# A change to a kernel

A Trainium2 kernel in Tile for eight cores. Each change is traced through the code before it is run; then its result is given, and at the end why.

## The inputs

From the reference program:

~~~python
kernel_name = 'mk_decoder_postln_d1_seqx_r8_bb0b5a'
~~~

The reference program's inputs, by name, type and shape, before any split over the cores:

~~~text
x: bfloat16 [16, 128, 128]
ctx_1024: bfloat16 [16, 128, 128]
L0_attn_Wq: bfloat16 [128, 128]
L0_attn_bq: bfloat16 [128]
L0_attn_Wk: bfloat16 [128, 128]
L0_attn_bk: bfloat16 [128]
L0_attn_Wv: bfloat16 [128, 128]
L0_attn_bv: bfloat16 [128]
L0_attn_Wo: bfloat16 [128, 128]
L0_attn_bo: bfloat16 [128]
L0_attn_Weq: bfloat16 [128, 128]
L0_attn_beq: bfloat16 [128]
L0_attn_Wek: bfloat16 [128, 128]
L0_attn_bek: bfloat16 [128]
L0_attn_amp_w: bfloat16 [16, 128]
L0_attn_amp_b: bfloat16 [16]
L0_attn_ph_w: bfloat16 [16, 128]
L0_attn_ph_b: bfloat16 [16]
L0_attn_mix_w: bfloat16 [16, 8, 8]
L0_attn_mix_b: bfloat16 [16, 8]
L0_attn_ln_g: bfloat16 [128]
L0_attn_ln_b: bfloat16 [128]
L0_xattn_Wq: bfloat16 [128, 128]
L0_xattn_bq: bfloat16 [128]
L0_xattn_Wk: bfloat16 [128, 128]
L0_xattn_bk: bfloat16 [128]
L0_xattn_Wv: bfloat16 [128, 128]
L0_xattn_bv: bfloat16 [128]
L0_xattn_Wo: bfloat16 [128, 128]
L0_xattn_bo: bfloat16 [128]
L0_ffn_gate_w: bfloat16 [16, 128]
L0_ffn_w1: bfloat16 [16, 128, 64]
L0_ffn_w3: bfloat16 [16, 128, 64]
L0_ffn_w2: bfloat16 [16, 64, 128]
~~~

## The kernel

This version passes the check below.

~~~python
from contextlib import ExitStack
import ml_dtypes
import numpy as np
from concourse import mybir
from concourse.libnrt import PhysicalAddress, get_dma_mask_from_physical, logical_to_physical_core_id
BF = mybir.dt.bfloat16
FH = mybir.dt.float16
F32 = mybir.dt.float32
I32 = mybir.dt.int32
ALU = mybir.AluOpType
AF = mybir.ActivationFunctionType
ET = mybir.EngineType
P = 128
H = 16
HD = 8
ISC = float(1.0 / np.sqrt(8.0))
RHI = 1e25
RT = float(np.sqrt(128.0))
R130 = float(np.sqrt(128.0 / 130.0))
def input_shard_spec():
    s = (("core_a", "core_b", "hbm"), None, None)
    return {"x": s, "ctx_1024": s}
def _tables():
    p = np.arange(P)
    mask4 = ((p[:, None] % 32) // 8 == np.arange(4)[None, :]).astype(np.float32)
    blk = ((p[:, None] // 8) == np.arange(H)[None, :]).astype(np.float32)
    sel = np.zeros((P, 8, P), np.float32)
    for a in range(8):
        for q in range(P):
            sel[2 * a + q // 64, a, q] = 1.0
    pos = 2 * (p % 64) + p // 64
    dec = 0.5 * np.exp(-0.1 * np.abs(pos[:, None] - pos[None, :]).astype(np.float32))
    bf = ml_dtypes.bfloat16
    return np.concatenate([mask4, blk], axis=1).astype(bf), sel.reshape(P, 1024).astype(bf), dec.astype(np.float32)
def _eps_cols():
    e = np.sqrt(64e-5)
    a = np.float16(e)
    return float(a), float(np.float16(e - float(a)))
def kernel(tc, ins, outs):
    nc = tc.nc
    out = outs[0]
    V, S, G, T = nc.vector, nc.scalar, nc.gpsimd, nc.tensor
    tb_np, sel_np, dec_np = _tables()
    tb_d = nc.inline_tensor(tb_np, name="c_tb")
    sel_d = nc.inline_tensor(sel_np, name="c_sel")
    dec_d = nc.inline_tensor(dec_np, name="c_dec")
    with (
        tc.sbuf_pool(name="const", bufs=1) as cp,
        tc.sbuf_pool(name="work", bufs=1) as wp,
        tc.sbuf_pool(name="exps", bufs=8) as ep,
        tc.psum_pool(name="sc", bufs=4) as scp,
        tc.psum_pool(name="mm", bufs=4) as mp,
        tc.manual_schedule(),
        ExitStack() as stack,
    ):
        def row(ap):
            return ap.rearrange("(o p) -> o p", o=1)
        def col(ap):
            return ap.rearrange("(p o) -> p o", o=1)
        A = lambda k: ins["L0_attn_" + k]
        X = lambda k: ins["L0_xattn_" + k]
        def load(eng, name, shape, src, dt=BF):
            t = cp.tile(shape, dt, name=name)
            eng.dma_start(out=t[:], in_=src)
            return t
        S.preload_act_table_set("silu_and_others")
        br = cp.tile([P, 160], BF, name="br")
        V.memset(br[:], 0.0)
        ones = cp.tile([P, 256], BF, name="ones")
        V.memset(ones[:], 1.0)
        apb = br[:, 0:32]
        xvrow = br[:, 32:160]
        sp, gp = nc.sync, nc.gpsimd
        x_sb = load(sp, "x_sb", [P, 2, P], ins["x"][:, :, :].rearrange("b t d -> t b d"))
        ident = cp.tile([P, P], BF, name="ident")
        G.memset(ident[:], 1.0)
        G.affine_select(out=ident[:], in_=ident[:], pattern=[[-1, P]], compare_op=ALU.is_equal, fill=0.0, base=0, channel_multiplier=1)
        Weq = load(gp, "Weq", [P, P], A("Weq")[:, :])
        tb = load(gp, "tb", [P, 20], tb_d[:, :])
        Wek = load(sp, "Wek", [P, P], A("Wek")[:, :])
        beq = load(gp, "beq", [P, 1], col(A("beq")[:]))
        bek = load(gp, "bek", [P, 1], col(A("bek")[:]))
        Wk = load(sp, "Wk", [P, P], A("Wk")[:, :])
        Wq = load(sp, "Wq", [P, P], A("Wq")[:, :])
        apw = cp.tile([32, P], BF, name="apw")
        sp.dma_start(out=apw[0:16, :], in_=A("amp_w")[:, :])
        sp.dma_start(out=apw[16:32, :], in_=A("ph_w")[:, :])
        gp.dma_start(out=apb[0:1, 0:16], in_=row(A("amp_b")[:]))
        gp.dma_start(out=apb[0:1, 16:32], in_=row(A("ph_b")[:]))
        bqc = load(gp, "bqc", [P, 1], col(A("bq")[:]))
        mixn = load(sp, "mixn", [P, HD], A("mix_w").rearrange("h o d -> (h o) d"))
        dec = load(sp, "dec", [P, P], dec_d[:, :], F32)
        Wv = load(sp, "Wv", [P, P], A("Wv")[:, :])
        rv = cp.tile([P, 256], BF, name="rv")
        bd = cp.tile([P, H, HD], BF, name="bd")
        G.tensor_tensor(bd[:], mixn[:].unsqueeze(1).to_broadcast([P, H, HD]), tb[:, 4:20].unsqueeze(2).to_broadcast([P, H, HD]), ALU.mult)
        G.tensor_copy(rv[:, 0:P], ident[:])
        bvc = load(gp, "bvc", [P, 1], col(A("bv")[:]))
        mbc = load(gp, "mbc", [P, 1], A("mix_b")[:, :].rearrange("h (d o) -> (h d) o", o=1))
        Wo = load(sp, "Wo", [P, P], A("Wo")[:, :])
        c_sb = load(sp, "c_sb", [P, 2, P], ins["ctx_1024"][:, :, :].rearrange("b t d -> t b d"))
        xWk = load(sp, "xWk", [P, P], X("Wk")[:, :])
        xWv = load(sp, "xWv", [P, P], X("Wv")[:, :])
        lnb = load(sp, "lnb", [P, P], row(A("ln_b")[:]).to_broadcast([P, P]))
        lng = load(sp, "lng", [P, P], row(A("ln_g")[:]).to_broadcast([P, P]))
        xWq = load(sp, "xWq", [P, P], X("Wq")[:, :])
        xWo = load(sp, "xWo", [P, P], X("Wo")[:, :])
        gw = load(sp, "gw", [16, P], ins["L0_ffn_gate_w"][:, :])
        boc = load(sp, "boc", [P, 1], col(A("bo")[:]))
        xbqc = load(sp, "xbqc", [P, 1], col(X("bq")[:]))
        sp.dma_start(out=xvrow[0:1, :], in_=row(X("bv")[:]))
        xboc = load(sp, "xboc", [P, 1], col(X("bo")[:]))
        w2 = load(sp, "w2", [P, 8, P], ins["L0_ffn_w2"][:, :, :].rearrange("(a e) i o -> (e i) a o", e=2))
        sel = load(sp, "sel", [P, 8, P], sel_d[:, :].rearrange("e (a q) -> e a q", a=8))
        w1 = load(sp, "w1", [P, 16, 64], ins["L0_ffn_w1"][:, :, :].rearrange("e h i -> h e i"))
        w3 = load(sp, "w3", [P, 16, 64], ins["L0_ffn_w3"][:, :, :].rearrange("e h i -> h e i"))
        pid = cp.tile([P, P], BF, name="pid")
        V.tensor_copy(pid[:].rearrange("p (s t) -> p s t", s=2), ident[:].rearrange("p (t s) -> p s t", s=2))
        nhz = cp.tile([P, 2], F32, name="nhz")
        V.memset(nhz[:, 0:1], -0.5)
        V.memset(nhz[:, 1:2], 0.0)
        nhalf = nhz[:, 0:1]
        vaug = wp.tile([P, 2, H, 9], FH, name="vaug")
        V.memset(vaug[:, :, :, 8:9], 1.0)
        v2aug = wp.tile([P, 2, H, 9], FH, name="v2aug")
        V.memset(v2aug[:, :, :, 8:9], 1.0)
        ea, eb = _eps_cols()
        epsc = cp.tile([P, 2], FH, name="epsc")
        V.memset(epsc[:], 0.0)
        for r, e in ((0, ea), (32, eb)):
            V.memset(epsc[r : r + 1, 0:1], e)
            V.memset(epsc[r : r + 1, 1:2], -e)
        em = [wp.tile([P, P], BF, name=f"em{b}") for b in range(2)]
        for b in range(2):
            V.memset(em[b][:], 0.0)
        every = wp.tile([64, 2, 8, 256], BF, name="every")
        FILL = {"s0": 2, "s1": 8, "x10": 15, "x11": 1, "c0": 2, "c1": 2, "x20": 2, "x21": 1, "ctx1": 6, "gpt1": 6, "q20": 4, "q21": 3}
        def warm(ap, n):
            for _ in range(n):
                T.matmul(ap, lhsT=ones[:, 0:P], rhs=ones[:, 0:P], start=True, stop=True, skip_group_check=True)
        def warmt(ap, n):
            idn = identh if ap.dtype == FH else ident
            for _ in range(n):
                T.transpose(ap, idn[:], idn[:])
        def tps(srcs, name="ps_t", dt=BF, idn=None):
            ps = mp.tile([P, len(srcs), P], dt, name=name, tag="mm")
            for i, s in enumerate(srcs):
                T.transpose(ps[:, i, : s.shape[0]], s, ident[: s.shape[0], : s.shape[0]])
            return ps
        def flat(t):
            return t.rearrange("p a b -> p (a b)")
        identh = cp.tile([P, P], FH, name="identh")
        V.tensor_copy(identh[:], ident[:])
        cen = cp.tile([P, P], BF, name="cen")
        V.tensor_scalar(cen[:], ident[:], -1.0 / P, None, ALU.add)
        cenh = cp.tile([P, P], FH, name="cenh")
        V.tensor_scalar(cenh[:], ident[:], -1.0 / P, None, ALU.add)
        xT = cp.tile([P, 2, P], BF, name="xT")
        xTf = flat(xT[:])
        psx = mp.tile([P, 2, P], F32, name="psx", tag="mm")
        warm(psx[:, 0, :], 16)
        for b in range(2):
            T.matmul(psx[:, b, :], lhsT=x_sb[:, b, :], rhs=pid[:], start=True, stop=True)
        V.tensor_copy(xT[:], psx[:])
        wA = cp.tile([P, 2, P], BF, name="wA")
        peq = scp.tile([P, 256], F32, name="peq", tag="sc")
        pek = scp.tile([P, 256], F32, name="pek", tag="sc")
        ps = mp.tile([P, 2, P], BF, name="ps_t", tag="mm")
        T.transpose(ps[:, 0, :], Wek[:], ident[:])
        warm(peq[:, 0:P], 3)
        T.transpose(ps[:, 1, :], Weq[:], ident[:])
        S.copy(wA[:], ps[:])
        maskrep = cp.tile([P, 4, P], FH, name="maskrep")
        V.tensor_copy(maskrep[:], tb[:, 0:4].unsqueeze(2).to_broadcast([P, 4, P]))
        warm(peq[:, 0:P], 5)
        for i, t in ((1, peq), (0, pek)):
            T.matmul(t[:], lhsT=wA[:, i, :], rhs=xTf, start=True, stop=True, skip_group_check=True)
        ekT = wp.tile([P, 256], FH, name="ekT")
        eqT = wp.tile([P, 256], FH, name="eqT")
        qT = wp.tile([P, 256], FH, name="qT")
        kT = wp.tile([P, 256], FH, name="kT")
        eqm = [wp.tile([P, 4, P], FH, name=f"eqm{b}") for b in range(2)]
        qm = [wp.tile([P, 4, P], FH, name=f"qm{b}") for b in range(2)]
        q2m = [wp.tile([P, 4, P], FH, name=f"q2m{b}") for b in range(2)]
        def masked(eng, dst, src):
            eng.tensor_tensor(dst[:], src.unsqueeze(1).to_broadcast([P, 4, P]), maskrep[:], ALU.mult)
        S.activation(eqT[:], peq[:], AF.Identity, bias=beq[:])
        wA2 = cp.tile([P, 2, P], BF, name="wA2")
        ps = tps([Wk[:], Wq[:]])
        S.activation(ekT[:], pek[:], AF.Identity, bias=bek[:])
        S.copy(wA2[:], ps[:])
        masked(V, eqm[0], eqT[:, 0:P])
        ps = tps([apw[:]])
        apT = cp.tile([P, 32], BF, name="apT")
        S.copy(apT[:], ps[:, 0, 0:32])
        pk_ = mp.tile([P, 256], F32, name="pk_", tag="mm")
        pq_ = mp.tile([P, 256], F32, name="pq_", tag="mm")
        mmp = [mp, "mm"]
        sct = {}
        ctxt = {}
        def hslice(j):
            return slice(32 * j, 32 * j + 32)
        def E(b, j):
            sc = scp.tile([P, 4, P], F32, name="sc", tag="sc")
            sct[b, j] = sc
            T.matmul(sc[:], lhsT=ekT[hslice(j), b * P : b * P + P], rhs=eqm[b][hslice(j)], start=True, stop=False, skip_group_check=True)
        def M(b, j):
            sc = sct[b, j]
            V.tensor_tensor(sc[:], sc[:], dec[:].unsqueeze(1).to_broadcast([P, 4, P]), ALU.mult)
        exs = {}
        def SM(b, j):
            sc = sct[b, j]
            T.matmul(sc[:], lhsT=kT[hslice(j), b * P : b * P + P], rhs=qm[b][hslice(j)], start=False, stop=True, skip_group_check=True)
        def EX(b, j):
            ex = ep.tile([P, 4, P], BF, name="ex")
            exs[b, j] = ex
            S.activation(ex[:], sct[b, j][:], AF.Exp, scale=ISC)
        def AVn(b):
            ctxt[b] = mmp[0].tile([P, H, 9], F32, name="ctx", tag=mmp[1])
        def AV(b, j, va):
            for h in range(4):
                T.matmul(ctxt[b][:, 4 * j + h, :], lhsT=exs[b, j][:, h, :], rhs=va[:, b, 4 * j + h, :], start=True, stop=True)
        def CS(b, js=range(4)):
            for j in js:
                sc = scp.tile([P, 4, P], F32, name="sc", tag="sc")
                T.matmul(sc[:], lhsT=k2T[hslice(j), b * P : b * P + P], rhs=q2m[b][hslice(j)], start=True, stop=True, skip_group_check=True)
                sct[b, j] = sc
        def CX(b, j):
            ex = ep.tile([P, 4, P], BF, name="ex")
            exs[b, j] = ex
            S.activation(ex[:], sct[b, j][:], AF.Exp, scale=ISC)
        rall = wp.tile([P, 4, H], F32, name="rall")
        t12 = wp.tile([P, 2, 2, H, HD], F32, name="t12")
        D = {}
        def n1(b, slot, name):
            ctx = ctxt[b]
            r = rall[:, slot, :]
            V.reciprocal(r, ctx[:, :, 8:9].rearrange("p h o -> p (h o)"))
            cn = wp.tile([P, H, HD], FH, name="cn_" + name)
            V.tensor_tensor(cn[:], ctx[:, :, 0:8], r.unsqueeze(2).to_broadcast([P, H, HD]), ALU.mult)
            D["cn", name] = cn
        def nT(name):
            pt = mmp[0].tile([P, P], FH, name="pt", tag=mmp[1])
            if mmp[1] == "mm":
                warmt(pt[:], FILL.get(name, 0))
            T.transpose(pt[:], D["cn", name][:].rearrange("p h d -> p (h d)"), identh[:])
            D["pt", name] = pt
        def n2(name, eng=None):
            ct = wp.tile([P, P], FH, name="ct_" + name)
            (S.copy if eng is S else V.tensor_copy)(ct[:], D["pt", name][:])
            D["ct", name] = ct
        def opre(name, res_l, res_r, bc, pool=None, tag=None):
            po = (pool or mmp[0]).tile([P, 130], F32, name="po", tag=tag or mmp[1])
            T.matmul(po[:, 128:130], lhsT=ones[:, 0:P], rhs=epsc[:], start=True, stop=True, skip_group_check=True)
            T.matmul(po[:, 0:P], lhsT=res_l, rhs=res_r, start=True, stop=False, skip_group_check=True)
            T.matmul(po[:, 0:P], lhsT=bc[:].to_broadcast([P, P]), rhs=cen[:], start=False, stop=False, skip_group_check=True)
            D["po", name] = po
        def opr(name, wo):
            T.matmul(D["po", name][:, 0:P], lhsT=D["ct", name][:], rhs=wo, start=False, stop=True, skip_group_check=True)
        def rstd(name):
            po = D["po", name]
            junk = wp.tile([P, 130], BF, name="jk_" + name)
            ss = wp.tile([P, 1], F32, name="ss_" + name)
            S.activation(junk[:], po[:], AF.Square, accum_out=ss[:])
            rs = wp.tile([P, 1], F32, name="rs_" + name)
            G.tensor_tensor(rs[:], ss[:], nhalf, ALU.pow)
            D["rs", name] = rs
        def rstd2(name, ks=range(3)):
            if 0 in ks:
                st = D["st", name] = wp.tile([P, 6], F32, name="st_" + name)
                V.bn_stats(st[:], D["po", name][:])
            if 1 in ks:
                mv = D["mv", name] = wp.tile([P, 2], F32, name="mv_" + name)
                V.bn_aggr(mv[:], D["st", name][:])
            if 2 in ks:
                rs = D["rs", name] = wp.tile([P, 1], F32, name="rs_" + name)
                G.tensor_tensor(rs[:], D["mv", name][:, 1:2], nhalf, ALU.pow)
        x1T = wp.tile([P, 2, P], FH, name="x1T")
        x2T = wp.tile([P, 2, P], FH, name="x2T")
        res = wp.tile([P, 2, P], BF, name="res")
        def z1(b):
            z = wp.tile([P, P], F32, name=f"z{b}")
            V.tensor_tensor(z[:], D["po", f"s{b}"][:, 0:P], lngs[:], ALU.mult)
            D["z", b] = z
        def z2(b):
            z = D["z", b]
            V.scalar_tensor_tensor(z[:], z[:], D["rs", f"s{b}"][:], xb[:, b, :], ALU.mult, ALU.add)
        def z3(b):
            st = wp.tile([P, 6], F32, name=f"st{b}")
            V.bn_stats(st[:], D["z", b][:])
            D["st", b] = st
        def z4(b):
            mv = wp.tile([P, 2], F32, name=f"mv{b}")
            V.bn_aggr(mv[:], D["st", b][:])
            D["mv", b] = mv
        def z5(b):
            r2 = wp.tile([P, 1], F32, name=f"r2{b}")
            ve = wp.tile([P, 1], F32, name=f"ve{b}")
            V.tensor_scalar(ve[:], D["mv", b][:, 1:2], 1e-5, None, ALU.add)
            G.tensor_tensor(r2[:], ve[:], nhalf, ALU.pow)
            D["r2", b] = r2
        def x1n(b):
            x1 = wp.tile([P, P], FH, name=f"x1{b}")
            V.tensor_scalar(x1[:], D["z", b][:], D["mv", b][:, 0:1], D["r2", b][:], ALU.subtract, ALU.mult)
            pt = mmp[0].tile([P, P], FH, name="pt", tag=mmp[1])
            if mmp[1] == "mm":
                warmt(pt[:], FILL.get(f"x1{b}", 0))
            T.transpose(pt[:], x1[:], identh[:])
            D["pt", f"x1{b}"] = pt
        def x1t(b):
            V.tensor_copy(x1T[:, b, :], D["pt", f"x1{b}"][:])
            pq2 = mmp[0].tile([P, P], F32, name="pq2", tag=mmp[1])
            if mmp[1] == "mm":
                warm(pq2[:], FILL.get(f"q2{b}", 0))
            T.matmul(pq2[:], lhsT=xWqT[:], rhs=x1T[:, b, :], start=True, stop=True)
            D["pq2", b] = pq2
        def q2(b):
            V.scalar_tensor_tensor(q2m[b][:], D["pq2", b][:].unsqueeze(1).to_broadcast([P, 4, P]), xbqc[:], maskrep[:], ALU.add, ALU.mult)
        def x2n(b):
            x2 = wp.tile([P, P], FH, name=f"x2{b}")
            V.tensor_scalar(x2[:], D["po", f"c{b}"][:, 0:P], D["rs", f"c{b}"][:], R130, ALU.mult, ALU.mult)
            pt = mmp[0].tile([P, P], FH, name="pt", tag=mmp[1])
            if mmp[1] == "mm":
                warmt(pt[:], FILL.get(f"x2{b}", 0))
            T.transpose(pt[:], x2[:], identh[:])
            D["pt", f"x2{b}"] = pt
        def x2t(b):
            V.tensor_copy(x2T[:, b, :], D["pt", f"x2{b}"][:])
        def g1(b):
            pl = mmp[0].tile([P, 16], F32, name="pl", tag=mmp[1])
            T.matmul(pl[:], lhsT=x2T[:, b, :], rhs=gwT[:], start=True, stop=True)
            m8 = wp.tile([P, 8], F32, name=f"m8{b}")
            V.max(m8[:], pl[:])
            t = wp.tile([P, 16], F32, name=f"t{b}")
            S.activation(t[:], pl[:], AF.Tanh, scale=-1.0, bias=m8[:, 0:1])
            D["g", b] = (pl, m8, t)
        def g2(b, k):
            pl, m8, t = D["g", b]
            if k == 0:
                D["dn", b] = wp.tile([P, 16], F32, name=f"dn{b}")
                D["ev", b] = wp.tile([P, 16], F32, name=f"ev{b}")
                D["sm", b] = wp.tile([P, 1], F32, name=f"sm{b}")
            dn, ev, sm = D["dn", b], D["ev", b], D["sm", b]
            if k == 0:
                V.tensor_scalar(dn[:], t[:], 1.0, None, ALU.add)
            elif k == 1:
                V.reciprocal(dn[:], dn[:])
            elif k == 2:
                V.scalar_tensor_tensor(dn[:], t[:], 1.0, dn[:], ALU.subtract, ALU.mult)
            elif k == 3:
                V.scalar_tensor_tensor(ev[:], pl[:], m8[:, 3:4], dn[:], ALU.is_ge, ALU.mult, accum_out=sm[:])
            elif k == 4:
                V.reciprocal(sm[:], sm[:])
            else:
                V.tensor_scalar(em[b][:, 0:16], ev[:], sm[:], None, ALU.mult)
        def g3a(b):
            pt = mmp[0].tile([P, P], BF, name="pt", tag=mmp[1])
            if mmp[1] == "mm":
                warmt(pt[:], FILL.get(f"gpt{b}", 0))
            T.transpose(pt[:], em[b][:], ident[:])
            D["gpt", b] = pt
        def g3b(b):
            scT = wp.tile([P, P], BF, name=f"scT{b}")
            V.tensor_copy(scT[:], D["gpt", b][:])
            D["scT", b] = scT
        def gu(b, c, n):
            t = scp.tile([P, 4, P], F32, name=n, tag="sc")
            D[n, b, c] = t
            w = w1 if n == "g" else w3
            for k in range(4):
                a = 4 * c + k
                T.matmul(t[:, k, :], lhsT=w[:, 2 * a : 2 * a + 2, :].rearrange("p e i -> p (e i)"), rhs=x2T[:, b, :], start=True, stop=True)
        def silu(b, c):
            sg = wp.tile([P, 4, P], BF, name=f"sg{b}{c}")
            S.activation(sg[:], D["g", b, c][:], AF.Silu)
            D["sg", b, c] = sg
        def uev(b, c):
            ue = wp.tile([P, 4, P], BF, name=f"ue{b}{c}")
            S.copy(ue[:], D["u", b, c][:])
            D["ue", b, c] = ue
        def mulu(b, c, eng=V):
            sg = D["sg", b, c]
            u = D["ue", b, c] if ("ue", b, c) in D else D["u", b, c]
            eng.tensor_tensor(sg[:], sg[:], u[:], ALU.mult)
        def pbm(b, c):
            pb = mmp[0].tile([P, 4, P], F32, name="pb", tag=mmp[1])
            for k in range(4):
                T.matmul(pb[:, k, :], lhsT=sel[:, 4 * c + k, :], rhs=D["scT", b][:], start=True, stop=True)
            D["pb", b, c] = pb
        def actm(b, c):
            act = wp.tile([P, 4, P], BF, name=f"act{b}{c}")
            V.tensor_tensor(act[:], D["sg", b, c][:], D["pb", b, c][:], ALU.mult)
            D["act", b, c] = act
        def fpre(b, po=None):
            po = po or mmp[0].tile([P, 130], F32, name="po", tag=mmp[1])
            T.matmul(po[:, 128:130], lhsT=ones[:, 0:P], rhs=epsc[:], start=True, stop=True, skip_group_check=True)
            T.matmul(po[:, 0:P], lhsT=x2T[:, b, :], rhs=cenh[:], start=True, stop=False, skip_group_check=True)
            D["po", f"f{b}"] = po
        def w2m(b, c):
            po = D["po", f"f{b}"]
            for k in range(4):
                T.matmul(po[:, 0:P], lhsT=D["act", b, c][:, k, :], rhs=w2c[:, 4 * c + k, :], start=False, stop=c == 1 and k == 3, skip_group_check=True)
        def fin(b):
            V.tensor_scalar(res[:, b, :], D["po", f"f{b}"][:, 0:P], D["rs", f"f{b}"][:], RT, ALU.mult, ALU.mult)
        def send(b):
            recv = cc.sems[b]
            for arm in tc.SwitchCoreId([ET.Pool], n=128):
                rank = arm.logical % 8
                base = arm.logical - rank
                phys = [logical_to_physical_core_id(base + r, arm.node_id_4, trn_type="TRN2") for r in range(8)]
                masks = [get_dma_mask_from_physical(p, phys[0]) for p in phys]
                pa = PhysicalAddress.from_phys(phys[0])
                for i in range(2):
                    cc.remote_dma(every[:, b, rank, i * P : i * P + P], res[64 * i : 64 * i + 64, b, :], remote_sem=recv,
                                  pid=pa.pnc, routing_id=pa.rid, dma_engine_mask=masks[rank])
                if rank == 0:
                    cc.wait_inc(recv, 2 * sum(bin(m).count("1") for m in masks), acquire=[every[:]])
            ov = out[:, :, :].rearrange("(r b) (p s) d -> b p r (s d)", b=2, s=2)
            st = (nc.scalar if b else nc.sync).dma_start(out=ov[b], in_=every[:, b])
            if b == 1:
                tc.declare_no_dep(st.ins, D["store"], reason="the two stores write disjoint rows of out")
            D["store"] = st.ins
        def guard():
            ok = wp.tile([P, 64], BF, name="ok")
            lo = wp.tile([P, 64], BF, name="lo")
            rf = rall[:].rearrange("p s h -> p (s h)")
            G.tensor_scalar(lo[:], rf, 1e-30, None, ALU.is_ge)
            G.tensor_scalar(ok[:], rf, RHI, None, ALU.is_le)
            G.tensor_tensor(ok[:], ok[:], lo[:], ALU.mult)
            D["ok"] = ok
        def guard2():
            pc = mp.tile([1, 64], F32, name="pc", tag="mm")
            T.matmul(pc[:], lhsT=ones[:, 0:1], rhs=D["ok"][:], start=True, stop=True)
            jk = wp.tile([1, 64], F32, name="jk_ok")
            fl = wp.tile([1, 1], F32, name="fl")
            S.activation(jk[:], pc[:], AF.Copy, accum_out=fl[:])
            D["fl"] = fl
        def softq(b, j, sc, ctx, va):
            mx = wp.tile([P, 4], F32, name="mx")
            V.tensor_reduce(mx[:], sc[:], mybir.AxisListType.X, ALU.max)
            V.tensor_scalar(mx[:], mx[:], -ISC, None, ALU.mult)
            ex = ep.tile([P, 4, P], BF, name="ex")
            for m in range(4):
                S.activation(ex[:, m, :], sc[:, m, :], AF.Exp, scale=ISC, bias=mx[:, m : m + 1])
            tp = scp.tile([P, 4, P], BF, name="tp", tag="sc")
            for m in range(4):
                T.transpose(tp[:, m, :], ex[:, m, :], ident[:])
            ext = ep.tile([P, 4, P], BF, name="ex")
            V.tensor_copy(ext[:], tp[:])
            for m in range(4):
                T.matmul(ctx[:, 4 * j + m, :], lhsT=ext[:, m, :], rhs=va[:, b, 4 * j + m, :], start=True, stop=True)
        def slow():
            mmp[0], mmp[1] = scp, "sc"
            S.preload_act_table_set("exp_and_others")
            km1 = wp.tile([P, 4, P], FH, name="km1")
            km2 = wp.tile([P, 4, P], FH, name="km2")
            q2T = wp.tile([P, P], FH, name="q2T")
            for b in range(2):
                bs = slice(b * P, b * P + P)
                ctx = flat(D["pb", 1, b][:])[:, 0:144].rearrange("p (h d) -> p h d", d=9)
                ctxt[b] = ctx
                masked(V, km1, ekT[:, bs])
                masked(V, km2, kT[:, bs])
                for j in range(4):
                    sc = scp.tile([P, 4, P], F32, name="sc", tag="sc")
                    T.matmul(sc[:], lhsT=eqT[hslice(j), bs], rhs=km1[hslice(j)], start=True, stop=False, skip_group_check=True)
                    V.tensor_tensor(sc[:], sc[:], dec[:].unsqueeze(1).to_broadcast([P, 4, P]), ALU.mult)
                    T.matmul(sc[:], lhsT=qT[hslice(j), bs], rhs=km2[hslice(j)], start=False, stop=True, skip_group_check=True)
                    softq(b, j, sc, ctx, vaug)
                n1(b, b, f"s{b}")
                nT(f"s{b}")
                n2(f"s{b}")
                opre(f"s{b}", xT[:, b, :], cen[:], boc)
                opr(f"s{b}", wOc[:])
                rstd(f"s{b}")
                z1(b)
                z2(b)
                z3(b)
                z4(b)
                z5(b)
                x1n(b)
                x1t(b)
                S.activation(q2T[:], D["pq2", b][:], AF.Identity, bias=xbqc[:])
                masked(V, km1, k2T[:, bs])
                for j in range(4):
                    sc = scp.tile([P, 4, P], F32, name="sc", tag="sc")
                    T.matmul(sc[:], lhsT=q2T[hslice(j)], rhs=km1[hslice(j)], start=True, stop=True, skip_group_check=True)
                    softq(b, j, sc, ctx, v2aug)
                n1(b, 2 + b, f"c{b}")
                nT(f"c{b}")
                n2(f"c{b}")
                opre(f"c{b}", x1T[:, b, :], cenh[:], xboc)
                opr(f"c{b}", xWoc[:])
                rstd2(f"c{b}")
                x2n(b)
                x2t(b)
            S.preload_act_table_set("silu_and_others")
            for b in range(2):
                g1(b)
                for k in range(6):
                    g2(b, k)
                g3a(b)
                g3b(b)
                fpre(b, D["po", f"f{b}"])
                for c in range(2):
                    gu(b, c, "g")
                    gu(b, c, "u")
                    silu(b, c)
                    uev(b, c)
                    mulu(b, c)
                    pbm(b, c)
                    actm(b, c)
                    w2m(b, c)
            rstd("f0")
            fin(0)
            mmp[0], mmp[1] = mp, "mm"
        pap = mp.tile([P, 2, 2, 16], F32, name="pap", tag="mm")
        psm = mp.tile([P, P], F32, name="psm", tag="mm")
        warm(psm[:], 5)
        for j in range(4):
            E(0, j)
        for b in range(2):
            o = pap[:, b].rearrange("p a h -> p (a h)")
            T.matmul(o, lhsT=xT[:, b, :], rhs=apT[:], start=True, stop=False, skip_group_check=True)
            T.matmul(o, lhsT=ones[:, 0:P], rhs=apb, start=False, stop=True, skip_group_check=True)
        T.matmul(pk_[:], lhsT=wA2[:, 0, :], rhs=xTf, start=True, stop=True, skip_group_check=True)
        T.matmul(pq_[:], lhsT=wA2[:, 1, :], rhs=xTf, start=True, stop=True, skip_group_check=True)
        T.matmul(psm[:], lhsT=bd[:].rearrange("p h d -> p (h d)"), rhs=ident[:], start=True, stop=True)
        ta = wp.tile([P, 2, 16], F32, name="ta")
        th = wp.tile([P, 2, 16], F32, name="th")
        s1 = wp.tile([P, 2, 16], F32, name="s1")
        s2 = wp.tile([P, 2, 16], F32, name="s2")
        S.activation(th[:], pap[:, :, 1, :], AF.Tanh)
        S.activation(ta[:], pap[:, :, 0, :], AF.Tanh, scale=0.5)
        S.activation(s1[:], th[:], AF.Sin, scale=3.1415925)
        S.activation(s2[:], th[:], AF.Sin, scale=3.1415925 / 2)
        S.copy(kT[:], pk_[:])
        S.activation(qT[:], pq_[:], AF.Identity, bias=bqc[:])
        S.preload_act_table_set("exp_and_others")
        M(0, 0)
        M(0, 1)
        V.tensor_copy(rv[:, P:256], psm[:])
        psv = mp.tile([P, 256], F32, name="psv", tag="mm")
        warm(psv[:, 0:P], 6)
        T.matmul(psv[:], lhsT=Wv[:], rhs=rv[:], start=True, stop=True)
        wV = cp.tile([P, 256], FH, name="wV")
        S.copy(wV[:], psv[:])
        masked(G, eqm[1], eqT[:, P:256])
        c12 = wp.tile([P, 2, 2, 16], F32, name="c12")
        aa = wp.tile([P, 2, 16], F32, name="aa")
        G.tensor_scalar(aa[:], ta[:], 1.0, 0.15, ALU.add, ALU.mult)
        G.tensor_tensor(s2[:], s2[:], s2[:], ALU.mult)
        G.tensor_scalar(s2[:], s2[:], -2.0, 1.0, ALU.mult, ALU.add)
        G.tensor_tensor(c12[:, :, 0, :], s2[:], aa[:], ALU.mult)
        G.tensor_tensor(c12[:, :, 1, :], s1[:], aa[:], ALU.mult)
        lngs = cp.tile([P, P], F32, name="lngs")
        G.tensor_scalar(lngs[:], lng[:], RT, None, ALU.mult)
        G.memset(every[:, 0].rearrange("p r f -> p (r f)").bitcast(F32), 0.0)
        masked(V, qm[0], qT[:, 0:P])
        psw = mp.tile([P, P], F32, name="psw", tag="mm")
        pvs = [mp.tile([P, 256], F32, name="pv", tag="mm") for _ in range(2)]
        def pvpre(b):
            pv = pvs[b]
            T.matmul(pv[:], lhsT=bvc[:].to_broadcast([P, P]), rhs=rv[:], start=True, stop=False, skip_group_check=True)
            T.matmul(pv[:, 128:256], lhsT=mbc[:].to_broadcast([P, P]), rhs=ident[:], start=False, stop=False, skip_group_check=True)
        def pvm(b):
            T.matmul(pvs[b][:], lhsT=xT[:, b, :], rhs=wV[:], start=False, stop=True, skip_group_check=True)
        pvpre(0)
        pvpre(1)
        SM(0, 0)
        SM(0, 1)
        warm(psw[:], 6)
        EX(0, 0)
        M(0, 2)
        M(0, 3)
        EX(0, 1)
        wB = cp.tile([P, 2, P], BF, name="wB")
        psB = mp.tile([P, 2, P], BF, name="ps_t", tag="mm")
        wOc = cp.tile([P, P], FH, name="wOc")
        T.transpose(psB[:, 0, :], xWk[:], ident[:])
        T.transpose(psB[:, 1, :], xWv[:], ident[:])
        pvm(0)
        pvm(1)
        warm(psw[:], 3)
        masked(V, qm[1], qT[:, P:256])
        def vmix1(b):
            sup = pvs[b][:, 128:256].rearrange("p (h d) -> p h d", d=8)
            for a, lo, hi, off in ((1, 1, 8, -1), (1, 0, 1, 7), (0, 0, 8, 0)):
                V.tensor_tensor(t12[:, b, a, :, lo:hi], sup[:, :, lo + off : hi + off],
                                c12[:, b, a, :].unsqueeze(2).to_broadcast([P, H, hi - lo]), ALU.mult)
            G.tensor_tensor(t12[:, b, 0], t12[:, b, 0], t12[:, b, 1], ALU.add)
        def vmix3(b):
            V.tensor_tensor(vaug[:, b, :, 0:8], pvs[b][:, 0:128].rearrange("p (h d) -> p h d", d=8), t12[:, b, 0], ALU.add)
        vmix1(0)
        SM(0, 2)
        SM(0, 3)
        EX(0, 2)
        vmix1(1)
        E(1, 0)
        EX(0, 3)
        M(1, 0)
        warm(psw[:], 7)
        E(1, 1)
        M(1, 1)
        vmix3(0)
        E(1, 2)
        warm(psw[:], 5)
        T.matmul(psw[:], lhsT=Wo[:], rhs=cen[:], start=True, stop=True)
        S.copy(wB[:], psB[:])
        SM(1, 0)
        E(1, 3)
        EX(1, 0)
        S.copy(wOc[:], psw[:])
        M(1, 2)
        SM(1, 1)
        EX(1, 1)
        M(1, 3)
        AVn(0)
        for j in range(4):
            AV(0, j, vaug)
        cT = cp.tile([P, 2, P], BF, name="cT")
        ps = tps([c_sb[:, 0, :], c_sb[:, 1, :]])
        S.copy(cT[:], ps[:])
        AVn(1)
        SM(1, 2)
        EX(1, 2)
        G.memset(every[:, 1].rearrange("p r f -> p (r f)").bitcast(F32), 0.0)
        cc = stack.enter_context(tc.collective(replica_groups=[list(range(8))], shared_outs=[every[:]], sems=2))
        SM(1, 3)
        EX(1, 3)
        n1(0, 0, "s0")
        opre("s0", xT[:, 0, :], cen[:], boc, scp, "sc")
        psb = scp.tile([P, 2, P], F32, name="psb", tag="sc")
        T.matmul(psb[:], lhsT=pid[:], rhs=x_sb[:], start=True, stop=False)
        T.matmul(psb[:], lhsT=ident[:], rhs=lnb[:].unsqueeze(1).to_broadcast([P, 2, P]), start=False, stop=True)
        xb = wp.tile([P, 2, P], F32, name="xb")
        S.copy(xb[:], psb[:])
        nT("s0")
        vmix3(1)
        n2("s0")
        warm(flat(ctxt[1][:])[:, 0:P], 7)
        opr("s0", wOc[:])
        for j in range(4):
            AV(1, j, vaug)
        rstd("s0")
        z1(0)
        n1(1, 1, "s1")
        nT("s1")
        opre("s1", xT[:, 1, :], cen[:], boc, scp, "sc")
        z2(0)
        z3(0)
        n2("s1")
        opr("s1", wOc[:])
        z4(0)
        z5(0)
        rstd("s1")
        psw = tps([xWq[:]])
        xWqT = cp.tile([P, P], BF, name="xWqT")
        S.copy(xWqT[:], psw[:, 0, :])
        pk2 = mp.tile([P, 256], F32, name="pk2", tag="mm")
        T.matmul(pk2[:], lhsT=wB[:, 0, :], rhs=flat(cT[:]), start=True, stop=True)
        k2T = wp.tile([P, 256], FH, name="k2T")
        S.copy(k2T[:], pk2[:])
        xWoc = cp.tile([P, P], FH, name="xWoc")
        psw = mp.tile([P, P], F32, name="psw", tag="mm")
        T.matmul(psw[:], lhsT=xWo[:], rhs=cen[:], start=True, stop=True)
        S.copy(xWoc[:], psw[:])
        psw = tps([gw[:]])
        gwT = cp.tile([P, 16], BF, name="gwT")
        S.activation(gwT[:], psw[:, 0, 0:16], AF.Copy, scale=0.5)
        w2j = wp.tile([P, P], BF, name="w2j")
        w2s = cp.tile([P, 8, 1], F32, name="w2s")
        for a in range(4):
            S.activation(w2j[:], w2[:, a, :], AF.Copy, scale=1.0 / P, accum_out=w2s[:, a, :])
        z1(1)
        x1n(0)
        z2(1)
        z3(1)
        x1t(0)
        z4(1)
        z5(1)
        for a in range(4, 8):
            S.activation(w2j[:], w2[:, a, :], AF.Copy, scale=1.0 / P, accum_out=w2s[:, a, :])
        q2(0)
        pv2 = mp.tile([P, 2, P], F32, name="pv2", tag="mm")
        warm(pv2[:, 0, :], 9)
        CS(0)
        x1n(1)
        for b in range(2):
            T.matmul(pv2[:, b, :], lhsT=ones[:, 0:P], rhs=xvrow, start=True, stop=False, skip_group_check=True)
            T.matmul(pv2[:, b, :], lhsT=cT[:, b, :], rhs=wB[:, 1, :], start=False, stop=True, skip_group_check=True)
        x1t(1)
        for j in range(4):
            CX(0, j)
        V.tensor_copy(v2aug[:, :, :, 0:8], pv2[:].rearrange("p b (h d) -> p b h d", d=8))
        q2(1)
        w2c = cp.tile([P, 8, P], FH, name="w2c")
        for a in range(0, 8, 2):
            G.tensor_tensor(w2c[:, a : a + 2], w2[:, a : a + 2], w2s[:, a : a + 2].to_broadcast([P, 2, P]), ALU.subtract)
        AVn(0)
        warm(flat(ctxt[0][:])[:, 0:P], 4)
        AV(0, 0, v2aug)
        AV(0, 1, v2aug)
        CS(1, range(3))
        AV(0, 2, v2aug)
        AV(0, 3, v2aug)
        CS(1, [3])
        n1(0, 2, "c0")
        opre("c0", x1T[:, 0, :], cenh[:], xboc)
        nT("c0")
        n2("c0")
        AVn(1)
        warm(flat(ctxt[1][:])[:, 0:P], 8)
        opr("c0", xWoc[:])
        CX(1, 0)
        CX(1, 1)
        CX(1, 2)
        CX(1, 3)
        S.preload_act_table_set("silu_and_others")
        rstd2("c0")
        warm(flat(ctxt[1][:])[:, 0:P], FILL["ctx1"])
        for j in range(4):
            AV(1, j, v2aug)
        n1(1, 3, "c1")
        opre("c1", x1T[:, 1, :], cenh[:], xboc)
        nT("c1")
        x2n(0)
        n2("c1")
        x2t(0)
        opr("c1", xWoc[:])
        rstd2("c1", [0])
        g1(0)
        rstd2("c1", [1, 2])
        gu(0, 0, "g")
        gu(0, 0, "u")
        silu(0, 0)
        g2(0, 0)
        g2(0, 1)
        gu(0, 1, "g")
        gu(0, 1, "u")
        uev(0, 0)
        x2n(1)
        g2(0, 2)
        g2(0, 3)
        x2t(1)
        g2(0, 4)
        g2(0, 5)
        silu(0, 1)
        g1(1)
        g3a(0)
        g3b(0)
        mulu(0, 0, G)
        gu(1, 0, "g")
        pbm(0, 0)
        g2(1, 0)
        g2(1, 1)
        g2(1, 2)
        g2(1, 3)
        actm(0, 0)
        g2(1, 4)
        g2(1, 5)
        uev(0, 1)
        mulu(0, 1, G)
        gu(1, 0, "u")
        silu(1, 0)
        g3a(1)
        g3b(1)
        gu(1, 1, "g")
        uev(1, 0)
        gu(1, 1, "u")
        pbm(0, 1)
        mulu(1, 0, G)
        guard()
        silu(1, 1)
        actm(0, 1)
        pbm(1, 0)
        fpre(0)
        w2m(0, 0)
        w2m(0, 1)
        uev(1, 1)
        mulu(1, 1)
        actm(1, 0)
        pbm(1, 1)
        rstd("f0")
        guard2()
        actm(1, 1)
        fpre(1)
        w2m(1, 0)
        w2m(1, 1)
        fin(0)
        bad = nc.values_load(D["fl"][0:1, 0:1].bitcast(I32), min_val=0, max_val=0x46000000, engines=[ET.DVE, ET.Activation, ET.PE, ET.Pool],
                             skip_runtime_bounds_check_because="a sum of 8192 flags, 0x46000000 as a float when all hold")
        with tc.If(bad < 0x46000000, preferred_fallthrough_block=False):
            slow()
        rstd("f1")
        fin(1)
        send(0)
        send(1)
~~~

## The check

Each version is built for the chip and then run in the instruction-level simulator with its race detector on. The run must end, and the outputs must be finite and agree with the reference within bounds. A version can fail by a data race, a semaphore race, a deadlock, NaN or inf, wrong values, a read of memory that it has not written, or a refusal by the build. The simulator fills memory that was never written with NaN and refuses most reads of bytes that still belong to an earlier tile. Tile gives a tile its slot at its first write; tiles of one tag take their slots in the order in which the code first writes them, while other ready work may be reordered; a deadlock over slots is found when the kernel is built. The race detector takes semaphore waits and drains, with what follows from them, as order. Queue order serves between TensorE's matmuls and transposes, except in the row-tile case below; on another engine it does not order a compute instruction's write after an earlier compute instruction's read, whatever the distance. It also counts as data races, when nothing orders them, two engines on one PSUM bank and 32-partition quadrant, reads included; two matmuls from different row tiles of one tiling mode into one bank and quadrant; and two Pool instructions in which different Q7 cores both read or both write the same 16 partitions, the cores being counted from each operand's start partition. A wait on an engine's compute instruction covers its earlier compute instructions. Most reads of SBUF or PSUM bytes last written under another tensor's name are refused, padding included.

## Change 1, to the kernel above

~~~diff
--- before.py
+++ after.py
@@ -134,7 +134,7 @@
         for b in range(2):
             V.memset(em[b][:], 0.0)
         every = wp.tile([64, 2, 8, 256], BF, name="every")
-        FILL = {"s0": 2, "s1": 8, "x10": 15, "x11": 1, "c0": 2, "c1": 2, "x20": 2, "x21": 1, "ctx1": 6, "gpt1": 6, "q20": 4, "q21": 3}
+        FILL = {"s0": 2, "s1": 8, "x10": 15, "x11": 1, "c0": 2, "c1": 2, "x20": 2, "x21": 4, "ctx1": 6, "gpt1": 6, "q20": 4, "q21": 3}
         def warm(ap, n):
             for _ in range(n):
                 T.matmul(ap, lhsT=ones[:, 0:P], rhs=ones[:, 0:P], start=True, stop=True, skip_group_check=True)
@@ -387,10 +387,15 @@
             for k in range(4):
                 T.matmul(pb[:, k, :], lhsT=sel[:, 4 * c + k, :], rhs=D["scT", b][:], start=True, stop=True)
             D["pb", b, c] = pb
-        def actm(b, c):
-            act = wp.tile([P, 4, P], BF, name=f"act{b}{c}")
-            V.tensor_tensor(act[:], D["sg", b, c][:], D["pb", b, c][:], ALU.mult)
-            D["act", b, c] = act
+        def actm(b, c, ks=range(4), src=None):
+            if ks[0] == 0:
+                D["act", b, c] = wp.tile([P, 4, P], BF, name=f"act{b}{c}")
+            k = slice(ks[0], ks[-1] + 1)
+            V.tensor_tensor(D["act", b, c][:, k], D["sg", b, c][:, k], (src or D["pb", b, c])[:, k], ALU.mult)
+        def pbev(b, c):
+            t = wp.tile([P, 4, P], BF, name=f"pbe{b}{c}")
+            S.copy(t[:], D["pb", b, c][:])
+            return t
         def fpre(b, po=None):
             po = po or mmp[0].tile([P, 130], F32, name="po", tag=mmp[1])
             T.matmul(po[:, 128:130], lhsT=ones[:, 0:P], rhs=epsc[:], start=True, stop=True, skip_group_check=True)
@@ -718,6 +723,7 @@
         CX(1, 3)
         S.preload_act_table_set("silu_and_others")
         rstd2("c0")
+        guard()
         warm(flat(ctxt[1][:])[:, 0:P], FILL["ctx1"])
         for j in range(4):
             AV(1, j, v2aug)
@@ -746,44 +752,45 @@
         g2(0, 4)
         g2(0, 5)
         silu(0, 1)
+        uev(0, 1)
+        mulu(0, 0, G)
+        mulu(0, 1, G)
         g1(1)
+        gu(1, 0, "g")
         g3a(0)
         g3b(0)
-        mulu(0, 0, G)
-        gu(1, 0, "g")
-        pbm(0, 0)
+        silu(1, 0)
+        gu(1, 0, "u")
+        uev(1, 0)
         g2(1, 0)
         g2(1, 1)
         g2(1, 2)
+        pbm(0, 0)
+        pbm(0, 1)
         g2(1, 3)
-        actm(0, 0)
+        actm(0, 0, range(2))
         g2(1, 4)
+        actm(0, 0, range(2, 4))
         g2(1, 5)
-        uev(0, 1)
-        mulu(0, 1, G)
-        gu(1, 0, "u")
-        silu(1, 0)
+        mulu(1, 0, G)
+        gu(1, 1, "g")
+        silu(1, 1)
+        gu(1, 1, "u")
+        uev(1, 1)
         g3a(1)
         g3b(1)
-        gu(1, 1, "g")
-        uev(1, 0)
-        gu(1, 1, "u")
-        pbm(0, 1)
-        mulu(1, 0, G)
-        guard()
-        silu(1, 1)
+        mulu(1, 1, G)
+        pbm(1, 0)
         actm(0, 1)
-        pbm(1, 0)
+        actm(1, 0)
+        pbm(1, 1)
         fpre(0)
         w2m(0, 0)
         w2m(0, 1)
-        uev(1, 1)
-        mulu(1, 1)
-        actm(1, 0)
-        pbm(1, 1)
+        pbe = pbev(1, 1)
         rstd("f0")
         guard2()
-        actm(1, 1)
+        actm(1, 1, src=pbe)
         fpre(1)
         w2m(1, 0)
         w2m(1, 1)
~~~

### Trace

**Step 1. The hunks in order.**
- `FILL["x21"]` goes from 1 to 4: more filler transposes into the "mm" tile `pt` of `x2n(1)`.
- `actm` takes a range `ks` and a source `src`; new `pbev` copies a `pb` PSUM tile to a new SBUF tile `pbe{b}{c}`, tag in "work", [128, 4, 128] bf16.
- `guard()` moves up, to directly after `rstd2("c0")`. It touches `rall`, `lo`, `ok`.
- In the FFN stretch, `uev`, `mulu`, `gu`, `silu`, `pbm`, `actm` change places (tags "sc" and "mm", 4 slots each); the two `mulu` on batch 1 are now both on Pool; the old `guard()` call goes; `actm(1, 1)` reads `pbe`.

**Step 2. `FILL["x21"]`.** `warmt(pt[:], FILL.get(f"x2{b}", 0))` runs four transposes of `identh` into `pt`, and then `T.transpose(pt[:], x2[:], identh[:])` overwrites the same bytes from the same engine. The Trainium skill states that a transpose of 2-byte elements overwrites and that PE writes land in issue order. The final contents are those of `x2`.

**Step 3. `actm` with ranges.** `actm(0, 0, range(2))` has `ks[0] == 0`, so it makes `act00` and writes slices 0:2. `actm(0, 0, range(2, 4))` skips the creation, takes `slice(2, 4)` and fills the rest. The default `range(4)` gives 0:4. The only reader, `w2m(0, 0)`, follows both halves. Inside `slow()` each call uses the default range and creates the tile anew, as the old body did. Every element of `act` is written before `w2m`.

**Step 4. `pbev(1, 1)`.** The ScalarE copy reads PSUM `pb` after `pbm(1, 1)` and writes all of `pbe11`: 4 × 128 × 2 = 1024 bytes per partition. `actm(1, 1, src=pbe)` then multiplies two SBUF bf16 tensors, both starting at partition 0. A PSUM source is legal on ScalarE, and the growth is 1 KiB. `pbe11` has its writer ahead of its reader.

**Step 5. Pool and PSUM.** Can `mulu(1, 1, G)` hand Pool a PSUM operand? `mulu` picks `D["ue", b, c]` when it exists. `uev(1, 1)` precedes `mulu(1, 1, G)`, and `uev(0, 1)`, `uev(1, 0)` and `uev(0, 0)` precede theirs. All of Pool's operands are SBUF tiles here.

**Step 6. "sc" slots.** First writes run g00, u00, g01, u01, g10, u10, g11, u11. The fifth, g10, needs g00 back: `silu(0, 0)` is long issued. u10 needs u00: `uev(0, 0)` is earlier. g11 needs g01: `silu(0, 1)` is earlier. u11 needs u01: `uev(0, 1)` now stands before `g1(1)`. No tile needs a reader that comes after its successor's first write.

**Step 7. "mm" slots.** The first writes from there on are pl0, pt(x21), pl1, gpt0, pb00, pb01, gpt1, pb10, pb11, po f0, pc, po f1.
- At pb00, pl1 is live until `g2(1, 3)`; pt(x21) was read by `x2t(1)`, pl0 by `g2(0, 3)`, and gpt0 by `g3b(0)`.
- At pb01 the live tiles are pl1, pb00 and pb01, three.
- gpt1 follows `g2(1, 3)`, so pl1 is free. pb10 follows `g3b(1)`, so at most pb00, pb01 and pb10 are live. pb11 follows `actm(0, 1)` and both halves of `actm(0, 0)`.
- `slow()` keeps pb10, pb11, po f0 and po f1 to the branch. With pb10, pb11 and f0 live, pc takes the fourth slot; f1 waits for the ScalarE read of pc in `guard2()`, which is issued ahead of it.

There is no slot cycle on this order, so the build has nothing to refuse from it.

**Step 8. The moved `guard()`.** Its reads are `rf = rall[:].rearrange("p s h -> p (s h)")`, all 4 × 16 = 64 columns, by `G.tensor_scalar(lo[:], rf, 1e-30, ...)` and `G.tensor_scalar(ok[:], rf, RHI, ...)`. Which lines write those columns?
- `n1(0, 0, "s0")` writes columns 0–15.
- `n1(1, 1, "s1")` writes columns 16–31.
- `n1(0, 2, "c0")` writes columns 32–47.
- `n1(1, 3, "c1")` writes columns 48–63, by `V.reciprocal(r, ...)` with `r = rall[:, 3, :]`.

The new code order is `n1(0, 2, "c0")`, …, `rstd2("c0")`, `guard()`, `warm(...)`, the `AV(1, j, v2aug)` loop, `n1(1, 3, "c1")`. At `guard()` three of the four slots are written.

**Step 9. Does anything else fill slot 3?** `rall = wp.tile([P, 4, H], F32, name="rall")` is followed by no memset, and "work" has one buffer per tag, with no second tile named `rall`. The other writers are the `n1` calls in `slow()`, which is traced after the fast path. Could the dependency tracking make `guard()` wait for `n1(1, 3, "c1")`? No: the read comes first in the code, so the relation is a write after a read, and it holds the `n1` write behind the guard's reads. The values it needs cannot even exist at that point, since the `AV(1, j, v2aug)` matmuls come later. So Pool reads 16 fp32 columns on all 128 partitions that no instruction has written.

**Step 10. What follows from that read.** With NaN in those bytes the comparisons would spoil the flag count and may send the run into `slow()`, which could still produce finite outputs. That does not rescue the version: the read of unwritten bytes itself is a failure. The old position, after `mulu(1, 0, G)`, stood behind all four `n1` calls.

**Step 11. Remaining places.** `guard2()` still follows `guard()` and finds `D["ok"]`. `pbm(0, 0)` and `pbm(0, 1)` follow `g3b(0)`; `pbm(1, 0)` and `pbm(1, 1)` follow `g3b(1)`. `fpre(0)` follows `x2t(0)`.

**Step 12. Weighing.** The slots, new operands and moved FFN pieces close. The certain fault is the early `guard()`, reading `rall[:, 3, :]` before `n1(1, 3, "c1")` on every schedule. The forecast is a refused read of memory never written, met first at `guard()`'s first comparison.

Verdict before the run: it reads memory that it has not written, or goes out of bounds (chance of passing: 3 in 100).

### Result

The version read memory that it had not written, or went out of bounds.

~~~text
concourse.bass_interp.WorkerFailure: Worker process crashed during simulation: 1 (exit code 1), 2 (exit code 1), 3 (exit code 1), 4 (exit code 1), 5 (exit code 1), 6 (exit code 1), 7 (exit code 1), 8 (exit code 1)
Worker 1 raised RuntimeError: Attempt to read data for sbuf tensor rall_279 (id: 68) accessed memory that's partially uninitialized
(The other workers' errors are in this exception's `raised`, and on stderr.)
~~~

## Trying a fix

Steps 8 and 9 found it: `rall_279` in the message is the tile `rall`, and its partial gap is columns 48–63, read by the moved `guard()`. The repair puts that call behind `n1(1, 3, "c1")`, after the `rstd` work of `c1`, still earlier than originally.

~~~diff
--- before.py
+++ after.py
@@ -724,5 +724,4 @@
         S.preload_act_table_set("silu_and_others")
         rstd2("c0")
-        guard()
         warm(flat(ctxt[1][:])[:, 0:P], FILL["ctx1"])
         for j in range(4):
@@ -738,4 +737,5 @@
         g1(0)
         rstd2("c1", [1, 2])
+        guard()
         gu(0, 0, "g")
         gu(0, 0, "u")
~~~

All four `n1` calls now precede both comparisons, so each of the 64 columns of `rall` is written and Tile makes Pool wait for the last `V.reciprocal`. The call takes no PSUM slot and adds no tile, and `guard2()` still follows. The crash could have hidden a fault in the reordered FFN stretch, but its "sc" and "mm" slots, the two `actm` halves and `pbe` all have writers ahead of readers. Chance of passing: 91 in 100.

The patched version passed the check.

The run confirms that `guard()` reads only written columns once it stands behind `n1(1, 3, "c1")`, and that the rest of the change passes with it; the version was not run on a chip. The patch cures the fault, and the order behind `n1(1, 3, "c1")` is one that the read needs. It gives up part of the earlier place: the guard no longer precedes the `AV(1, j, v2aug)` loop, and also stands behind `rstd2("c1", [1, 2])`. No hunk was tested alone.

## Why change 1 failed

The deciding rule, from the stated check, is that memory must be written before it is read. Tile does not supply the missing order, because a read placed before the write becomes a write after a read. Before the change, the place after `mulu(1, 0, G)` put the guard behind all four `n1` calls.

On a chip (not run) the code shows the guard would judge leftover bytes for slot 3, so it could take `slow()` needlessly or miss an out-of-range reciprocal of batch 1. Whether the outputs would be wrong is not settled.

The trace in hindsight. Steps 8 and 9 decided it. The word "partially" in the message matches three slots written out of four. The patched version keeps the slot order of steps 6 and 7, the `pbe` copy and the split `actm`, so its pass closes those doubts for the simulator. Step 10's effect of NaN on the flag count is not shown by any run.

To carry over. When a whole-tile reader such as a guard is moved earlier, list the instructions that write parts of that tile and check that those standing before the new place cover every element the reader reads.
